# A change to a kernel

A Trainium2 kernel in Tile for eight cores. Each change is traced through the code before it is run; then its result is given, and at the end why.

## The inputs

From the reference program:

~~~python
kernel_name = 'mk_adaln_d1_jaxref_r8_361d2b'
~~~

The reference program's inputs, by name, type and shape, before any split over the cores:

~~~text
L0_attn_x: bfloat16 [2, 1024, 256]
L0_attn_wq: bfloat16 [256, 2048]
L0_attn_bq: bfloat16 [2048]
L0_attn_wkv: bfloat16 [256, 1024]
L0_attn_bkv: bfloat16 [1024]
L0_attn_wo: bfloat16 [2048, 256]
L0_ffn_gate_w: bfloat16 [8, 256]
L0_ffn_expert_w: bfloat16 [8, 256, 256]
L0_ffn_expert_b: bfloat16 [8, 256]
L0_c: bfloat16 [2, 256]
L0_wmod: bfloat16 [256, 1536]
~~~

## The kernel

This version passes the check below.

~~~python
import ml_dtypes
import numpy as np
import concourse.bass as bass
from concourse import mybir
BF = mybir.dt.bfloat16
F32 = mybir.dt.float32
ALU = mybir.AluOpType
ACT = mybir.ActivationFunctionType
T = 1024
E = 256
D = 128
NH = 4
SCALE = float(1.0 / np.sqrt(128.0))
EPS = 1e-5
RL_MIN = 1e-30
RL_MAX = 1e30
def input_shard_spec():
    grp = ("core_b", "hbm")
    return {
        "L0_attn_x": ("core_a", None, None),
        "L0_attn_wq": (None, grp),
        "L0_attn_bq": (grp,),
        "L0_attn_wkv": (None, grp),
        "L0_attn_bkv": (grp,),
        "L0_attn_wo": (grp, None),
        "L0_ffn_expert_w": (("core_a", "core_b", "hbm"), None, None),
    }
def _bf(a):
    return np.ascontiguousarray(a, dtype=np.float32).astype(ml_dtypes.bfloat16)
def _pe_t():
    pos = np.arange(T, dtype=np.float32)[:, None]
    i = np.arange(0, D, 2, dtype=np.float32)
    inv_freq = np.exp(-(np.log(np.float32(10000.0)) * i / np.float32(D))).astype(np.float32)
    ang = pos * inv_freq
    pe = np.zeros((T, D), dtype=np.float32)
    pe[:, 0::2] = np.sin(ang)
    pe[:, 1::2] = np.cos(ang)
    return _bf(pe.T)
def _sel():
    s = np.zeros((5, 128, 128), dtype=np.float32)
    for q in range(128):
        s[4, q, (q % 8) * 16 + q // 8] = 1.0
    for t in range(4):
        for k in range(128):
            b, i = k // 64, k % 16
            s[t, k, b * 64 + t * 16 + i] = 1.0
    return _bf(s.transpose(1, 0, 2))
def kernel(tc, ins, outs):
    nc = tc.nc
    x = ins["L0_attn_x"]
    wq, bq = ins["L0_attn_wq"], ins["L0_attn_bq"]
    wkv, bkv = ins["L0_attn_wkv"], ins["L0_attn_bkv"]
    wo = ins["L0_attn_wo"]
    gate_w, ew, eb = ins["L0_ffn_gate_w"], ins["L0_ffn_expert_w"], ins["L0_ffn_expert_b"]
    c, wmod = ins["L0_c"], ins["L0_wmod"]
    out = outs[0]
    pe_d = nc.inline_tensor(_pe_t(), name="pe_t")
    sel_d = nc.inline_tensor(_sel(), name="sel_t")
    with (
        tc.sbuf_pool(name="const", bufs=1) as cp,
        tc.sbuf_pool(name="work", bufs=2) as wp,
        tc.sbuf_pool(name="pp", bufs=14) as pp,
        tc.psum_pool(name="psS", bufs=3) as psS,
        tc.psum_pool(name="psO", bufs=1) as psO,
        tc.psum_pool(name="psM", bufs=2) as psM,
    ):
        V, S, P, G = nc.vector, nc.scalar, nc.tensor, nc.gpsimd
        x_sb = cp.tile([128, 8, E], BF, name="x_sb")
        x_res = cp.tile([128, 8, E], BF, name="x_res")
        c3 = cp.tile([3, E], BF, name="c3")
        wmod_sb = cp.tile([128, 2, 6 * E], BF, name="wmod_sb")
        wkv_sb = cp.tile([128, 2, 256], BF, name="wkv_sb")
        wq_sb = cp.tile([128, 2, 512], BF, name="wq_sb")
        peT = cp.tile([128, T], BF, name="peT")
        b6 = cp.tile([6, D], BF, name="b6")
        ew_sb = cp.tile([128, 2, E], BF, name="ew_sb")
        wo_sb = cp.tile([128, NH, E], BF, name="wo_sb")
        gw_sb = cp.tile([8, E], BF, name="gw_sb")
        eb_sb = cp.tile([8, E], BF, name="eb_sb")
        sel = cp.tile([128, 5, 128], BF, name="sel")
        ident = cp.tile([128, 128], BF, name="ident")
        ones_bf = cp.tile([128, 128], BF, name="ones_bf")
        eps_t = cp.tile([128, 1], F32, name="eps_t")
        warm = cp.tile([128, 512], BF, name="warm")
        s6 = cp.tile([128, 2, 8], BF, name="s6")
        sg = cp.tile([128, 2, 4], F32, name="sg")
        modT = cp.tile([128, 16, 4], F32, name="modT")
        ca1 = cp.tile([128, 2], F32, name="ca1")
        gT = cp.tile([128, 2, 2, 4], F32, name="gT")
        gc1 = cp.tile([128, 2, 2, 4], F32, name="gc1")
        gc2 = cp.tile([128, 2, 2, 4], F32, name="gc2")
        hT = [cp.tile([128, T], BF, name=f"hT{k}") for k in range(2)]
        mv = cp.tile([128, 8, 2], F32, name="mv")
        rstd = cp.tile([128, 8], F32, name="rstd")
        xn = cp.tile([128, 8, E], BF, name="xn")
        bT = cp.tile([128, 8], F32, name="bT")
        KT = cp.tile([128, T], BF, name="KT")
        QT = cp.tile([128, NH, T], BF, name="QT")
        rla = cp.tile([128, 8, NH], F32, name="rla")
        Va = cp.tile([128, 8, 130], BF, name="Va")
        wo_ga = cp.tile([128, NH, E], BF, name="wo_ga")
        gaR = cp.tile([128, E], BF, name="gaR")
        gwT = cp.tile([128, 2, 8], BF, name="gwT")
        gbR = cp.tile([128, E], F32, name="gbR")
        cbR = cp.tile([128, E], F32, name="cbR")
        sbR = cp.tile([128, E], F32, name="sbR")
        WeT = cp.tile([128, 8, 2, E], BF, name="WeT")
        ewT = cp.tile([128, 2, E], BF, name="ewT")
        PIECES = ((0, 4), (4, 3), (7, 1))
        pay = [cp.tile([128, n * E + 2 * (q == 7)], BF, name=f"pay{q}") for q, n in PIECES]
        rcv = [cp.tile([128, n * E + 2 * (q == 7)], BF, name=f"rcv{q}") for q, n in PIECES]
        fin = [cp.tile([128, 8, E], BF, name=f"fin{p}") for p in range(2)]
        mine = [cp.tile([128, E], BF, name=f"mine{p}") for p in range(2)]
        rcv_s = [cp.tile([128, 4 * E], BF, name=f"rcv_s{p}") for p in range(2)]
        fin_s = [cp.tile([128, 8, E], BF, name=f"fin_s{p}") for p in range(2)]
        mine_s = [cp.tile([128, E], BF, name=f"mine_s{p}") for p in range(2)]
        xb = x[0, :, :].rearrange("(n p) e -> p n e", p=128)
        wmod_r = wmod[:, :].rearrange("(k p) n -> p k n", p=128)
        with tc.collective(
            replica_groups=[list(range(8))],
            shared_outs=[WeT[:]] + [t[:] for t in rcv + fin + rcv_s + fin_s],
            sems=11,
        ) as cc, tc.manual_schedule():
            def all_gather(dst, src, sem):
                inc = cc.remote_dma_broadcast_einops(dst, src, remote_sem=sem, repeat="R p f -> S p R f")
                cc.wait_inc(sem, inc, acquire=[dst])
            def all_to_all(dst, src, sem):
                inc = cc.remote_dma_broadcast_einops(dst, src, remote_sem=sem, rearrange="R (S i) f -> S (R i) f")
                cc.wait_inc(sem, inc, acquire=[dst])
            S.preload_act_table_set("natural_log_exp_and_others")
            pid = nc.scalar.partition_id()
            nc.sync.dma_start(out=x_sb[:, 0:2, :], in_=xb[:, 0:2, :])
            nc.sync.dma_start(out=c3[1:3, :], in_=c[:, :])
            nc.sync.dma_start(out=x_sb[:, 2:4, :], in_=xb[:, 2:4, :])
            nc.scalar.dma_start(out=c3[0:1, :], in_=c[bass.ds(pid // 4, 1), :])
            nc.sync.dma_start(out=wmod_sb[:, :, 0:512], in_=wmod_r[:, :, 0:512])
            nc.sync.dma_start(out=wkv_sb[:], in_=wkv[:, :].rearrange("(k p) n -> p k n", p=128))
            nc.sync.dma_start(out=wq_sb[:], in_=wq[:, :].rearrange("(k p) n -> p k n", p=128))
            nc.sync.dma_start(out=peT[:, 0:512], in_=pe_d[:, 0:512])
            nc.sync.dma_start(out=x_sb[:, 4:8, :], in_=xb[:, 4:8, :])
            nc.sync.dma_start(out=wmod_sb[:, :, 512:768], in_=wmod_r[:, :, 512:768])
            nc.sync.dma_start(out=wo_sb[:], in_=wo[:, :].rearrange("(h p) n -> p h n", p=128))
            nc.sync.dma_start(out=peT[:, 512:1024], in_=pe_d[:, 512:1024])
            nc.sync.dma_start(out=sel[:], in_=sel_d[:])
            nc.sync.dma_start(out=ew_sb[:], in_=ew[0, :, :].rearrange("(k p) d -> p k d", p=128))
            nc.sync.dma_start(out=wmod_sb[:, :, 768:1536], in_=wmod_r[:, :, 768:1536])
            for n in range(8):
                nc.sync.dma_start(
                    out=x_res[:, n, :], in_=x[0, n * 128 : (n + 1) * 128, :].rearrange("(i s) e -> s i e", s=8)
                )
            G.memset(ones_bf[:], 1.0)
            G.memset(eps_t[:], EPS)
            G.affine_select(
                out=ident[:], in_=ones_bf[:], pattern=[[1, 128]], compare_op=ALU.is_equal, fill=0.0, base=0,
                channel_multiplier=-1,
            )
            nc.gpsimd.dma_start(out=b6[0:4, :], in_=bq[:].rearrange("(h p) -> h p", p=128))
            nc.gpsimd.dma_start(out=b6[4:6, :], in_=bkv[:].rearrange("(o p) -> o p", o=2))
            G.memset(Va[:, :, 128:130], 1.0)
            nc.gpsimd.dma_start(out=gw_sb[:], in_=gate_w[:, :])
            nc.gpsimd.dma_start(out=eb_sb[:], in_=eb[:, :])
            def warm_up(n, pool=psM, tag="m"):
                pw = pool.tile([128, 512], F32, tag=tag, name="ps_warm")
                for _ in range(n):
                    P.matmul(pw[:], lhsT=warm[:, 0:128], rhs=warm[:], start=True, stop=True)
            def mod_matmuls(lo, hi, pool=psM, tag="m"):
                psm = pool.tile([128, 512], F32, tag=tag, name="ps_mod")
                for ch in range(lo, hi):
                    for k in range(2):
                        P.matmul(
                            psm[:, (ch - lo) * 8 : (ch - lo) * 8 + 6],
                            lhsT=wmod_sb[:, k, ch * 128 : (ch + 1) * 128],
                            rhs=s6[:, k, 0:6],
                            start=(k == 0),
                            stop=(k == 1),
                        )
                v = psm[:, 0 : (hi - lo) * 8].rearrange("p (n c) -> p n c", c=8)
                hi_t = cp.tile([128, 8, 4], F32, name=f"modhi{lo}")
                V.tensor_copy(hi_t[:, 0 : hi - lo, 0:3], v[:, :, 0:3])
                return v, hi_t
            def mod_finish(lo, hi, v, hi_t):
                V.tensor_tensor(modT[:, lo:hi, 0:3], hi_t[:, 0 : hi - lo, 0:3], v[:, :, 3:6], ALU.add)
            reps = {}
            def rep_of(name, src, own=False):
                reps[name] = []
                for k in range(2):
                    t = cp.tile([128, 128], BF, name=f"rep_{name}{k}")
                    if own:
                        G.tensor_copy(t[:], src[:, k, 0:1].broadcast_to([128, 128]))
                    else:
                        G.tensor_copy(
                            t[:].rearrange("p (b m) -> p b m", b=2),
                            src[:, k, 1:3].unsqueeze(2).broadcast_to([128, 2, 64]),
                        )
                    reps[name].append(t)
            def row_of(name):
                psr = psM.tile([128, 512], F32, tag="m", name="ps_row")
                for k in range(2):
                    P.matmul(
                        psr[:, k * 128 : (k + 1) * 128], lhsT=reps[name][k][:], rhs=ident[:], start=True, stop=True
                    )
                return psr[:, 0:E]
            def stats(ns):
                sts = []
                for n in ns:
                    st = wp.tile([128, 6], F32, tag="st", bufs=4, name="st")
                    V.bn_stats(st[:], x_sb[:, n, :])
                    sts.append(st)
                for n, st in zip(ns, sts):
                    V.bn_aggr(mv[:, n, :], st[:])
            def rstd_of(dst, var):
                t1 = wp.tile([128, 8], F32, tag="lnv", name="lnv")
                n = dst.shape[1]
                S.activation(t1[:, 0:n], var, ACT.Ln, bias=eps_t[:])
                S.activation(dst, t1[:, 0:n], ACT.Exp, scale=-0.5)
            def normalise(n):
                V.tensor_scalar(
                    xn[:, n, :], x_sb[:, n, :], mv[:, n, 0:1], rstd[:, n : n + 1], ALU.subtract, ALU.mult
                )
            pst = {}
            def ln_transposes(n):
                hh = n // 4
                if n % 4 == 0:
                    for k in range(2):
                        pst[k] = psM.tile([128, 512], BF, tag="m", name=f"ps_t{k}")
                for k in range(2):
                    P.transpose(
                        pst[k][:, (n % 4) * 128 : (n % 4) * 128 + 128], xn[:, n, k * 128 : (k + 1) * 128], ident[:]
                    )
            def hT_evac(hh):
                cs = slice(hh * 512, (hh + 1) * 512)
                V.tensor_scalar(hT[0][:, cs], pst[0][:], ca1[:, 0:1], modT[:, 0, 0:1], ALU.mult, ALU.add)
                S.activation(hT[1][:, cs], pst[1][:], ACT.Identity, bias=modT[:, 1, 0:1], scale=ca1[:, 1:2])
            def evac_bias_pe(dst, ps, bias, cs, add):
                if add:
                    qb = wp.tile([128, 512], BF, tag="qb", bufs=3, name="qb")
                    S.activation(qb[:], ps[:], ACT.Identity, bias=bias)
                    eng = V if add == "dve" else G
                    return lambda: eng.tensor_tensor(dst, qb[:], peT[:, cs], ALU.add)
                V.scalar_tensor_tensor(dst, ps[:], bias, peT[:, cs], ALU.add, ALU.add)
                return lambda: None
            def k_proj(hh, add=None):
                cs = slice(hh * 512, (hh + 1) * 512)
                psk = psM.tile([128, 512], F32, tag="m", name="ps_k")
                for k in range(2):
                    P.matmul(psk[:], lhsT=wkv_sb[:, k, 0:128], rhs=hT[k][:, cs], start=(k == 0), stop=(k == 1))
                return evac_bias_pe(KT[:, cs], psk, bT[:, 4:5], cs, add)
            def q_proj(hh, h, add=None, pool=psS, tag="S"):
                cs = slice(hh * 512, (hh + 1) * 512)
                psq = pool.tile([128, 512], F32, tag=tag, name="ps_q")
                for k in range(2):
                    P.matmul(
                        psq[:], lhsT=wq_sb[:, k, h * 128 : (h + 1) * 128], rhs=hT[k][:, cs],
                        start=(k == 0), stop=(k == 1),
                    )
                return evac_bias_pe(QT[:, h, cs], psq, bT[:, h : h + 1], cs, add)
            def v_proj(hh):
                psv = psM.tile([128, 4, 128], F32, tag="m", name="ps_v")
                for n in range(4):
                    for k in range(2):
                        P.matmul(
                            psv[:, n, :],
                            lhsT=hT[k][:, hh * 512 + n * 128 : hh * 512 + (n + 1) * 128],
                            rhs=wkv_sb[:, k, 128:256],
                            start=(k == 0),
                            stop=(k == 1),
                        )
                S.copy(Va[:, hh * 4 : hh * 4 + 4, 0:128], psv[:])
            pts = {}
            acc_o = {}
            def s_unit(qt, kb):
                pss = psS.tile([128, 512], F32, tag="S", name="ps_s")
                P.matmul(
                    pss[:], lhsT=KT[:, kb * 128 : (kb + 1) * 128], rhs=QT[:, :, qt * 128 : (qt + 1) * 128],
                    start=True, stop=True,
                )
                pt = pp.tile([128, 512], BF, tag="P", name="pt")
                S.activation(pt[:], pss[:], ACT.Exp, scale=SCALE)
                if kb == qt:
                    dv = pt[:].rearrange("p (h q) -> p h q", h=NH)
                    G.affine_select(
                        out=dv, in_=dv, pattern=[[0, NH], [1, 128]], compare_op=ALU.is_ge, fill=0.0, base=0,
                        channel_multiplier=-1,
                    )
                pts[(qt, kb)] = pt
            def pv_unit(qt, kb, first, last):
                if first:
                    acc_o[0] = psO.tile([128, 512], F32, tag="oA", name="ps_oA")
                    acc_o[1] = psO.tile([128, 512], F32, tag="oB", name="ps_oB")
                pt = pts.pop((qt, kb))
                for h in range(NH):
                    P.matmul(
                        acc_o[h // 2][:, (h % 2) * 129 : (h % 2) * 129 + 129],
                        lhsT=pt[:, h * 128 : (h + 1) * 128],
                        rhs=Va[:, kb, 0:129],
                        start=(first and h % 2 == 0),
                        stop=last,
                        skip_group_check=True,
                    )
            at_of, aT_of = {}, {}
            def o_evac(qt, split=False):
                at, rls, ovs = [], [], []
                for i in range(2):
                    ov = acc_o[i][:, 0:258].rearrange("p (h c) -> p h c", h=2)
                    rl = rla[:, qt, 2 * i : 2 * i + 2]
                    V.reciprocal(rl, ov[:, :, 128])
                    rls.append(rl)
                    ovs.append(ov)
                for i in range(2):
                    t = wp.tile([128, 2, 128], BF, tag=f"at{i}", name="at")
                    if split and i == 1:
                        for h in range(2):
                            S.mul(t[:, h, :], ovs[i][:, h, 0:128], rls[i][:, h : h + 1])
                    else:
                        V.tensor_tensor(
                            t[:], ovs[i][:, :, 0:128], rls[i].unsqueeze(2).broadcast_to([128, 2, 128]), ALU.mult
                        )
                    at.append(t)
                at_of[qt] = at
            def o_transposes(qt, split=False):
                at = at_of.pop(qt)
                aT = [wp.tile([128, 2, 128], BF, tag=f"aT{i}", bufs=4, name="aT") for i in range(2)]
                if split:
                    for i in range(2):
                        psa = psM.tile([128, 2, 128], BF, tag="m", name="ps_at")
                        for h in range(2):
                            P.transpose(psa[:, h, :], at[i][:, h, :], sel[:, 4, :])
                        if i == 0:
                            V.tensor_scalar(aT[i][:], psa[:], bT[:, 5:6], None, ALU.add)
                        else:
                            S.activation(aT[i][:], psa[:], ACT.Identity, bias=bT[:, 5:6])
                else:
                    psa = psM.tile([128, NH, 128], BF, tag="m", name="ps_at")
                    for h in range(NH):
                        P.transpose(psa[:, h, :], at[h // 2][:, h % 2, :], sel[:, 4, :])
                    for i in range(2):
                        V.tensor_scalar(aT[i][:], psa[:, 2 * i : 2 * i + 2, :], bT[:, 5:6], None, ALU.add)
                aT_of[qt] = aT
            def out_proj(qt):
                aT = aT_of.pop(qt)
                piece = 0 if qt < 4 else 1 if qt < 7 else 2
                q0 = PIECES[piece][0]
                psp = psM.tile([128, 512], F32, tag="m", name="ps_p")
                for h in range(NH):
                    P.matmul(
                        psp[:, 0:E], lhsT=aT[h // 2][:, h % 2, :], rhs=wo_ga[:, h, :],
                        start=(h == 0), stop=(h == NH - 1),
                    )
                V.scalar_tensor_tensor(
                    pay[piece][:, (qt - q0) * E : (qt - q0 + 1) * E], x_res[:, qt, :], 0.25, psp[:, 0:E],
                    ALU.mult, ALU.add,
                )
            WOVEN, TAIL, SLOW = range(3)
            def moe(p, mode, src, mine, fin, sems):
                tail = mode == TAIL
                ps1 = psM.tile([128, 512], F32, tag="m", name="ps_x1")
                for t in range(4):
                    if tail and t == 3:
                        warm_up(1, psS, "S")
                    P.matmul(ps1[:, 0:E], lhsT=sel[:, t, :], rhs=src[t], start=(t == 0), stop=(t == 3))
                yield
                if tail:
                    warm_up(7, psS, "S")
                st = wp.tile([128, 6], F32, tag="st", bufs=4, name="st2")
                V.bn_stats(st[:], ps1[:, 0:E])
                mv2 = wp.tile([128, 2], F32, tag="mv2", name="mv2")
                V.bn_aggr(mv2[:], st[:])
                yield
                rs2 = wp.tile([128, 1], F32, tag="rs2", name="rs2")
                rstd_of(rs2[:], mv2[:, 1:2])
                xc = wp.tile([128, E], F32, tag="xc", name="xc")
                V.scalar_tensor_tensor(xc[:], ps1[:, 0:E], mv2[:, 0:1], cbR[:], ALU.subtract, ALU.mult)
                yield
                x1 = wp.tile([128, E], F32, tag="x1", name="x1")
                S.copy(x1[:], ps1[:, 0:E])
                h2 = wp.tile([128, E], BF, tag="h2", name="h2")
                V.scalar_tensor_tensor(h2[:], xc[:], rs2[:], sbR[:], ALU.mult, ALU.add)
                yield
                h2T = []
                for k in range(2):
                    pst2 = psM.tile([128, 128], BF, tag="m", name="ps_h2")
                    P.transpose(pst2[:], h2[:, k * 128 : (k + 1) * 128], ident[:])
                    t = wp.tile([128, 128], BF, tag=f"h2T{k}", name=f"h2T{k}")
                    if k == 0:
                        V.tensor_copy(t[:], pst2[:])
                    else:
                        S.copy(t[:], pst2[:])
                    h2T.append(t)
                yield
                psg = psM.tile([128, 512], F32, tag="m", name="ps_g")
                for k in range(2):
                    P.matmul(psg[:, 0:8], lhsT=h2T[k][:], rhs=gwT[:, k, :], start=(k == 0), stop=(k == 1))
                def y_mm(j):
                    if mode == WOVEN and j % 2 == 0:
                        psy = psO.tile([128, 512], F32, tag="acc", name="ps_y")
                    elif mode == WOVEN:
                        psy = psM.tile([128, 512], F32, tag="m", name="ps_y")
                    elif tail and j == 3:
                        psy = psO.tile([128, 512], F32, tag="oA", name="ps_y")
                    else:
                        psy = psS.tile([128, 512], F32, tag="S", name="ps_y")
                    for k in range(2):
                        P.matmul(
                            psy[:], lhsT=h2T[k][:], rhs=WeT[:, 2 * j : 2 * j + 2, k, :],
                            start=(k == 0), stop=(k == 1),
                        )
                    return psy
                psy = {}
                if tail:
                    for j in range(4):
                        psy[j] = y_mm(j)
                else:
                    psy[0] = y_mm(0)
                yield
                lg = wp.tile([128, 8], F32, tag="lg", name="lg")
                V.tensor_copy(lg[:], psg[:, 0:8])
                mx = wp.tile([128, 8], F32, tag="mx", name="mx")
                V.max(mx[:], lg[:])
                nm = wp.tile([128, 1], F32, tag="nm", name="nm")
                V.tensor_scalar(nm[:], mx[:, 0:1], -1.0, None, ALU.mult)
                ee = wp.tile([128, 8], F32, tag="ee", name="ee")
                S.activation(ee[:], lg[:], ACT.Exp, bias=nm[:])
                yield
                ww = wp.tile([128, 8], F32, tag="ww", name="ww")
                sm = wp.tile([128, 1], F32, tag="sm", name="sm")
                V.scalar_tensor_tensor(ww[:], lg[:], mx[:, 1:2], ee[:], ALU.is_ge, ALU.mult, accum_out=sm[:])
                wb = wp.tile([128, 8], BF, tag="wb", name="wb")
                G.tensor_copy(wb[:], ww[:])
                psw = psM.tile([128, 128], BF, tag="m", name="ps_w")
                wT = wp.tile([8, 128], BF, tag="wT", name="wT")
                t1 = wp.tile([128, E], F32, tag="t1", name="t1")
                if tail:
                    ys = [wp.tile([128, 2, E], BF, tag=f"ys{j}", name=f"ys{j}") for j in range(4)]
                    psb = psO.tile([128, 512], F32, tag="acc", name="ps_acc")
                    P.transpose(psw[0:8, :], wb[:], ident[:])
                    for j in range(4):
                        for i in range(2):
                            e = 2 * j + i
                            y = psy[j][:, i * E : (i + 1) * E]
                            if j % 2 == 0:
                                V.tensor_scalar(ys[j][:, i, :], y, ww[:, e : e + 1], None, ALU.mult)
                            else:
                                S.mul(ys[j][:, i, :], y, ww[:, e : e + 1])
                    V.tensor_copy(wT[:], psw[0:8, :])
                    V.reciprocal(sm[:], sm[:])
                    order = [(0, 0), (1, 0), (0, 1), (1, 1), (2, 0), (3, 0), (2, 1), (3, 1)]
                    for n, (j, i) in enumerate(order):
                        if n == 7:
                            P.matmul(psb[:, 0:E], lhsT=wT[:], rhs=eb_sb[:], start=False, stop=False)
                        P.matmul(psb[:, 0:E], lhsT=ident[:], rhs=ys[j][:, i, :], start=(n == 0), stop=(n == 7))
                    V.tensor_tensor(t1[:], psb[:, 0:E], gbR[:], ALU.mult)
                else:
                    acc = wp.tile([128, E], F32, tag="acc", name="acc")
                    def y_add(j):
                        for i in range(2):
                            e = 2 * j + i
                            y = psy[j][:, i * E : (i + 1) * E]
                            if e == 0:
                                V.tensor_scalar(acc[:], y, ww[:, 0:1], None, ALU.mult)
                            else:
                                V.scalar_tensor_tensor(acc[:], y, ww[:, e : e + 1], acc[:], ALU.mult, ALU.add)
                    y_add(0)
                    yield
                    P.transpose(psw[0:8, :], wb[:], ident[:])
                    V.tensor_copy(wT[:], psw[0:8, :])
                    psy[1] = y_mm(1)
                    y_add(1)
                    yield
                    psy[2] = y_mm(2)
                    y_add(2)
                    yield
                    psy[3] = y_mm(3)
                    yield
                    y_add(3)
                    V.reciprocal(sm[:], sm[:])
                    yield
                    psb = psM.tile([128, 512], F32, tag="m", name="ps_acc")
                    P.matmul(psb[:, 0:E], lhsT=wT[:], rhs=eb_sb[:], start=True, stop=True)
                    V.scalar_tensor_tensor(acc[:], psb[:, 0:E], 1.0, acc[:], ALU.mult, ALU.add)
                    yield
                    V.tensor_tensor(t1[:], acc[:], gbR[:], ALU.mult)
                V.scalar_tensor_tensor(mine[p][:], t1[:], sm[:], x1[:], ALU.mult, ALU.add)
                if tail:
                    for bb in range(2):
                        rows = slice(bb * 64, bb * 64 + 64)
                        all_gather(fin[p][rows, :, :], mine[p][rows, :], sems[bb])
                    for bb in range(2):
                        store(p, fin, nc.sync, bb, bb + 1)
                else:
                    all_gather(fin[p][:], mine[p][:], sems[0])
            def store(p, fin, eng, b0=0, b1=2):
                ov = out[b0:b1, p * 512 : (p + 1) * 512, :].rearrange("b (m r) e -> b m (r e)", r=8)
                eng.dma_start(out=ov, in_=fin[p][b0 * 64 : b1 * 64, :, :].rearrange("p r e -> p (r e)"))
            def slow_path():
                pay_s = cp.tile([128, 8 * E], BF, name="pay_s")
                maskw = cp.tile([128, 2 * T], F32, name="maskw")
                G.memset(maskw[:], 3.0e38)
                G.affine_select(
                    out=maskw[:], in_=maskw[:], pattern=[[-1, 2 * T]], compare_op=ALU.is_ge, fill=-3.0e38,
                    base=T - 128, channel_multiplier=1,
                )
                with tc.For_i(0, 8, 1) as qt:
                    aTs = [wp.tile([128, 128], BF, tag=f"aTs{h}", name="aTs") for h in range(NH)]
                    for h in range(NH):
                        sm_t = wp.tile([128, T], F32, tag="sm_t", name="sm_t")
                        for i in range(2):
                            pss = psS.tile([128, 512], F32, tag="S", name="ps_ss")
                            P.matmul(
                                pss[:], lhsT=QT[:, h, bass.ds(qt * 128, 128)], rhs=KT[:, i * 512 : (i + 1) * 512],
                                start=True, stop=True,
                            )
                            V.scalar_tensor_tensor(
                                sm_t[:, i * 512 : (i + 1) * 512], pss[:], SCALE,
                                maskw[:, bass.ds((7 - qt) * 128 + i * 512, 512)], ALU.mult, ALU.min,
                            )
                        nmx = wp.tile([128, 1], F32, tag="nmx", name="nmx")
                        V.tensor_reduce(nmx[:], sm_t[:], mybir.AxisListType.X, ALU.max, negate=True)
                        pb = wp.tile([128, T], BF, tag="pb", name="pb")
                        ls = wp.tile([128, 1], F32, tag="ls", name="ls")
                        S.activation(pb[:], sm_t[:], ACT.Exp, bias=nmx[:], accum_out=ls[:])
                        psp_t = psM.tile([128, 8, 128], BF, tag="m", name="ps_pt")
                        for kb in range(8):
                            P.transpose(psp_t[:, kb, :], pb[:, kb * 128 : (kb + 1) * 128], ident[:])
                        pT = wp.tile([128, 8, 128], BF, tag="pT", name="pT")
                        V.tensor_copy(pT[:], psp_t[:])
                        pso_s = psM.tile([128, 512], F32, tag="m", name="ps_os")
                        for kb in range(8):
                            P.matmul(
                                pso_s[:, 0:128], lhsT=pT[:, kb, :], rhs=Va[:, kb, 0:128], start=(kb == 0), stop=(kb == 7)
                            )
                        V.reciprocal(ls[:], ls[:])
                        at_s = wp.tile([128, 128], BF, tag="at_s", name="at_s")
                        V.tensor_scalar(at_s[:], pso_s[:, 0:128], ls[:], None, ALU.mult)
                        psa_s = psM.tile([128, 128], BF, tag="m", name="ps_as")
                        P.transpose(psa_s[:], at_s[:], sel[:, 4, :])
                        V.tensor_scalar(aTs[h][:], psa_s[:], bT[:, 5:6], None, ALU.add)
                    psp = psM.tile([128, 512], F32, tag="m", name="ps_ps")
                    for h in range(NH):
                        P.matmul(psp[:, 0:E], lhsT=aTs[h][:], rhs=wo_ga[:, h, :], start=(h == 0), stop=(h == NH - 1))
                    V.scalar_tensor_tensor(
                        pay_s[:, bass.ds(qt * E, E)], x_res[:, bass.ds(qt, 1), :].rearrange("p o e -> p (o e)"), 0.25,
                        psp[:, 0:E], ALU.mult, ALU.add,
                    )
                for p in range(2):
                    all_to_all(rcv_s[p][:], pay_s[:, p * 4 * E : (p + 1) * 4 * E], cc.sems[7 + p])
                for p in range(2):
                    src = [rcv_s[p][:, t * E : (t + 1) * E] for t in range(4)]
                    for _ in moe(p, SLOW, src, mine_s, fin_s, cc.sems[9 + p : 10 + p]):
                        pass
                    store(p, fin_s, nc.sync)
            V.memset(warm[:], 0.0)
            warm_up(6)
            psc = psM.tile([128, 512], BF, tag="m", name="ps_c")
            for k in range(2):
                P.transpose(psc[:, k * 4 : k * 4 + 3], c3[:, k * 128 : (k + 1) * 128], ident[0:3, 0:3])
            cv = psc[:, 0:8].rearrange("p (k c) -> p k c", k=2)[:, :, 0:3]
            warm_up(2, psS, "S")
            stats((0, 1))
            lnv0 = wp.tile([128, 8], F32, tag="lnv", name="lnv")
            S.activation(lnv0[:, 0:2], mv[:, 0:2, 1], ACT.Ln, bias=eps_t[:])
            S.activation(sg[:, :, 0:3], cv, ACT.Exp, scale=-1.0)
            S.activation(rstd[:, 0:2], lnv0[:, 0:2], ACT.Exp, scale=-0.5)
            sts = []
            for n in (2, 3):
                st = wp.tile([128, 6], F32, tag="st", bufs=4, name="st")
                V.bn_stats(st[:], x_sb[:, n, :])
                sts.append(st)
            V.tensor_scalar(sg[:, :, 0:3], sg[:, :, 0:3], 1.0, None, ALU.add)
            V.bn_aggr(mv[:, 2, :], sts[0][:])
            V.bn_aggr(mv[:, 3, :], sts[1][:])
            rstd_of(rstd[:, 2:4], mv[:, 2:4, 1])
            V.reciprocal(sg[:, :, 0:3], sg[:, :, 0:3])
            normalise(0)
            V.tensor_tensor(s6[:, :, 0:3], sg[:, :, 0:3], cv, ALU.mult)
            V.tensor_tensor(sg[:, :, 0:3], sg[:, :, 0:3], cv, ALU.mult)
            normalise(1)
            V.tensor_tensor(s6[:, :, 3:6], sg[:, :, 0:3], s6[:, :, 0:3], ALU.subtract)
            normalise(2)
            normalise(3)
            for n in range(2):
                ln_transposes(n)
            psm = psO.tile([128, 512], F32, tag="acc", name="ps_mod0")
            for ch in range(4):
                for k in range(2):
                    for j in range(2):
                        P.matmul(
                            psm[:, ch * 4 : ch * 4 + 3], lhsT=wmod_sb[:, k, ch * 128 : (ch + 1) * 128],
                            rhs=s6[:, k, j * 3 : j * 3 + 3], start=(k == 0 and j == 0), stop=(k == 1 and j == 1),
                        )
            pmv = psm[:, 0:16].rearrange("p (n c) -> p n c", c=4)
            V.tensor_scalar(ca1[:], pmv[:, 2:4, 0], 1.0, None, ALU.add)
            V.tensor_copy(modT[:, 0:2, 0:3], pmv[:, 0:2, 0:3])
            for n in range(2, 4):
                ln_transposes(n)
            hT_evac(0)
            psc2 = psO.tile([128, 512], BF, tag="oA", name="ps_c2")
            P.transpose(psc2[:, 0:6], b6[:, :], ident[0:6, 0:6])
            V.tensor_copy(bT[:, 0:6], psc2[:, 0:6])
            stats((4, 5))
            q_proj(0, 0)
            fk = k_proj(0, "dve")
            f1 = q_proj(0, 1, "pool")
            fk()
            f1()
            q_proj(0, 2)
            f3 = q_proj(0, 3, "dve", psO, "oB")
            f3()
            v_proj(0)
            stats((6, 7))
            def second_half():
                gsrc = modT[:, 4:16, :].rearrange("p (a b) c -> p a b c", a=2)[:, :, 0:2, 0:3]
                v, hi_t = mod_matmuls(4, 12, psO, "acc")
                yield
                rstd_of(rstd[:, 4:8], mv[:, 4:8, 1])
                mod_finish(4, 12, v, hi_t)
                yield
                normalise(4)
                normalise(5)
                V.tensor_scalar(gc1[:, :, :, 0:3], gsrc, 0.0, 2.0, ALU.is_ge, ALU.mult)
                yield
                ln_transposes(4)
                ln_transposes(5)
                normalise(6)
                normalise(7)
                V.tensor_scalar(gc1[:, :, :, 0:3], gc1[:, :, :, 0:3], -1.0, None, ALU.add)
                yield
                ln_transposes(6)
                ln_transposes(7)
                hT_evac(1)
                V.tensor_tensor(gc2[:, :, :, 0:3], gc1[:, :, :, 0:3], gsrc, ALU.mult)
                yield
                k_proj(1)
                V.scalar_tensor_tensor(
                    gT[:, :, :, 0:3], gc2[:, :, :, 0:3], 0.25, gc1[:, :, :, 0:3], ALU.max, ALU.mult
                )
                rep_of("ga", gT[:, 0], own=True)
                yield
                f = q_proj(1, 1, "pool")
                f()
                yield
                S.copy(gaR[:], row_of("ga"))
                f = q_proj(1, 3, "pool")
                f()
                rep_of("sb", modT[:, 6:8, :])
                yield
                q_proj(1, 0)
                yield
                q_proj(1, 2)
                v_proj(1)
                V.tensor_tensor(wo_ga[:], wo_sb[:], gaR[:].unsqueeze(1).broadcast_to([128, NH, E]), ALU.mult)
                rep_of("cb", modT[:, 8:10, :])
                rep_of("gb", gT[:, 1])
                yield
            def middle():
                psw = psM.tile([128, 2, E], BF, tag="m", name="ps_we")
                for ko in range(2):
                    for kd in range(2):
                        P.transpose(
                            psw[:, kd, ko * 128 : (ko + 1) * 128], ew_sb[:, ko, kd * 128 : (kd + 1) * 128], ident[:]
                        )
                S.copy(ewT[:], psw[:])
                all_gather(
                    WeT[:].rearrange("p r k f -> p r (k f)"), ewT[:].rearrange("p k f -> p (k f)"), cc.sems[0]
                )
                yield
                S.copy(sbR[:], row_of("sb"))
                yield
                S.activation(cbR[:], row_of("cb"), ACT.Identity, bias=1.0)
                yield
                S.copy(gbR[:], row_of("gb"))
                yield
                psg = psM.tile([128, 1024], BF, tag="m", name="ps_gw")
                for k in range(2):
                    P.transpose(psg[:, k * 8 : k * 8 + 8], gw_sb[:, k * 128 : (k + 1) * 128], ident[0:8, 0:8])
                V.tensor_copy(gwT[:], psg[:, 0:16].rearrange("p (k e) -> p k e", k=2))
                yield
            s_list = [(qt, kb) for qt in range(8) for kb in [qt] + list(range(qt))]
            p_list = [(qt, kb) for qt in range(8) for kb in list(range(qt)) + [qt]]
            LAG = 3
            NS = len(s_list)
            O_STEP = {0: 11, 1: 12, 2: 13, 3: 14}
            MOE0_AT = (18, 19, 20, 21, 22, 24, 25, 27, 29, 31, 33, 35, 36)
            seq, n = [], 0
            for m in range(len(p_list) + LAG):
                n = m - LAG
                if m < NS:
                    seq.append(("S", m))
                if n >= 0:
                    seq.append(("P", n))
            i = 0
            while i < len(seq) - 2:
                kind, idx = seq[i]
                if kind == "P" and idx > 0 and p_list[idx][0] != p_list[idx - 1][0] and seq[i + 1][0] == "S":
                    seq[i], seq[i + 1] = seq[i + 1], seq[i]
                    i += 1
                i += 1
            events = {}
            half = second_half()
            fillers = [half]
            moe0 = moe(0, WOVEN, [rcv[0][:, t * E : (t + 1) * E] for t in range(4)], mine, fin, cc.sems[4:5])
            step = -1
            for kind, idx in seq:
                if kind == "S":
                    step += 1
                    if s_list[idx] == (4, 4):
                        for _ in half:
                            pass
                        fillers = [middle()]
                    s_unit(*s_list[idx])
                    if step < LAG:
                        for f in fillers:
                            next(f, None)
                    continue
                qt, kb = p_list[idx]
                n = idx + LAG
                pv_unit(qt, kb, idx == 0 or p_list[idx - 1][0] != qt, kb == qt)
                if kb == qt and qt < 7:
                    o_evac(qt, split=True)
                    events.setdefault(n + 2, []).append(("T", qt))
                    events.setdefault(max(n + 4, O_STEP.get(qt, 0)), []).append(("O", qt))
                for what, q in events.pop(n, []):
                    if what == "T":
                        o_transposes(q)
                    else:
                        out_proj(q)
                        if q == 3:
                            all_to_all(rcv[0][:], pay[0][:], cc.sems[1])
                        if q == 6:
                            all_to_all(rcv[1][:], pay[1][:], cc.sems[2])
                for f in fillers:
                    next(f, None)
                if n in MOE0_AT:
                    next(moe0)
            assert not events
            o_evac(7, split=True)
            for f in fillers:
                for _ in f:
                    pass
            okc = cp.tile([128, 8 * NH], F32, name="okc")
            okb = cp.tile([128, 1], BF, name="okb")
            rlf = rla[:].rearrange("p q h -> p (q h)")
            V.tensor_scalar(okc[:], rlf, RL_MAX, None, ALU.is_le)
            V.scalar_tensor_tensor(okc[:], rlf, RL_MIN, okc[:], ALU.is_ge, ALU.mult, accum_out=okb[:])
            warm_up(2, psS, "S")
            o_transposes(7, split=True)
            pso = psO.tile([128, 512], F32, tag="oA", name="ps_ok")
            P.matmul(pso[:, 0:1], lhsT=ones_bf[:], rhs=okb[:], start=True, stop=True)
            V.tensor_scalar(
                pay[2][:, E : E + 2], pso[:, 0:1].broadcast_to([128, 2]), float(128 * 8 * NH), None, ALU.is_equal
            )
            warm_up(1, psS, "S")
            out_proj(7)
            all_to_all(rcv[2][:], pay[2][:], cc.sems[3])
            for _ in moe0:
                pass
            store(0, fin, nc.sync)
            warm_up(3, psS, "S")
            bad_t = cp.tile([1, 1], mybir.dt.int32, name="bad")
            src = [rcv[1][:, t * E : (t + 1) * E] for t in range(3)] + [rcv[2][:, 0:E]]
            for step, _ in enumerate(moe(1, TAIL, src, mine, fin, cc.sems[5:7])):
                if step == 5:
                    psf = psO.tile([128, 512], F32, tag="oB", name="ps_flag")
                    P.matmul(psf[0:1, 0:1], lhsT=rcv[2][:, E : E + 1], rhs=ones_bf[:, 0:1], start=True, stop=True)
            V.tensor_scalar(bad_t[:], psf[0:1, 0:1], 128.0, None, ALU.not_equal)
            bad = nc.values_load(bad_t[0:1, 0:1], min_val=0, max_val=1)
            with tc.If(bad > 0):
                slow_path()
~~~

## The check

Each version is built for the chip and then run in the instruction-level simulator with its race detector on. The run must end, and the outputs must be finite and agree with the reference within bounds. A version can fail by a data race, a semaphore race, a deadlock, NaN or inf, wrong values, a read of memory that it has not written, or a refusal by the build. The simulator fills memory that was never written with NaN and refuses most reads of bytes that still belong to an earlier tile. Tile gives a tile its slot at its first write; tiles of one tag take their slots in the order in which the code first writes them, while other ready work may be reordered; a deadlock over slots is found when the kernel is built.

## Change 1, to the kernel above

~~~diff
--- before.py
+++ after.py
@@ -218,54 +218,47 @@
                     xn[:, n, :], x_sb[:, n, :], mv[:, n, 0:1], rstd[:, n : n + 1], ALU.subtract, ALU.mult
                 )
             pst = {}
-            def ln_transposes(n):
-                hh = n // 4
-                if n % 4 == 0:
+            def ln_transposes(n, w, pool=psM, tags=("m", "m")):
+                if n % w == 0:
                     for k in range(2):
-                        pst[k] = psM.tile([128, 512], BF, tag="m", name=f"ps_t{k}")
+                        pst[k] = pool.tile([128, w * 128], BF, tag=tags[k], name=f"ps_t{k}")
+                c = (n % w) * 128
                 for k in range(2):
-                    P.transpose(
-                        pst[k][:, (n % 4) * 128 : (n % 4) * 128 + 128], xn[:, n, k * 128 : (k + 1) * 128], ident[:]
-                    )
-            def hT_evac(hh):
-                cs = slice(hh * 512, (hh + 1) * 512)
+                    P.transpose(pst[k][:, c : c + 128], xn[:, n, k * 128 : (k + 1) * 128], ident[:])
+            def hT_evac(cs, both=False):
                 V.tensor_scalar(hT[0][:, cs], pst[0][:], ca1[:, 0:1], modT[:, 0, 0:1], ALU.mult, ALU.add)
-                S.activation(hT[1][:, cs], pst[1][:], ACT.Identity, bias=modT[:, 1, 0:1], scale=ca1[:, 1:2])
-            def evac_bias_pe(dst, ps, bias, cs, add):
-                if add:
-                    qb = wp.tile([128, 512], BF, tag="qb", bufs=3, name="qb")
-                    S.activation(qb[:], ps[:], ACT.Identity, bias=bias)
-                    eng = V if add == "dve" else G
-                    return lambda: eng.tensor_tensor(dst, qb[:], peT[:, cs], ALU.add)
-                V.scalar_tensor_tensor(dst, ps[:], bias, peT[:, cs], ALU.add, ALU.add)
-                return lambda: None
-            def k_proj(hh, add=None):
-                cs = slice(hh * 512, (hh + 1) * 512)
-                psk = psM.tile([128, 512], F32, tag="m", name="ps_k")
-                for k in range(2):
-                    P.matmul(psk[:], lhsT=wkv_sb[:, k, 0:128], rhs=hT[k][:, cs], start=(k == 0), stop=(k == 1))
-                return evac_bias_pe(KT[:, cs], psk, bT[:, 4:5], cs, add)
-            def q_proj(hh, h, add=None, pool=psS, tag="S"):
-                cs = slice(hh * 512, (hh + 1) * 512)
-                psq = pool.tile([128, 512], F32, tag=tag, name="ps_q")
+                if both:
+                    V.tensor_scalar(hT[1][:, cs], pst[1][:], ca1[:, 1:2], modT[:, 1, 0:1], ALU.mult, ALU.add)
+                else:
+                    S.activation(hT[1][:, cs], pst[1][:], ACT.Identity, bias=modT[:, 1, 0:1], scale=ca1[:, 1:2])
+            def proj(cs, w, dst, bias, eng, pool, tag):
+                n = cs.stop - cs.start
+                ps = pool.tile([128, 512], F32, tag=tag, name="ps_qk")
                 for k in range(2):
                     P.matmul(
-                        psq[:], lhsT=wq_sb[:, k, h * 128 : (h + 1) * 128], rhs=hT[k][:, cs],
-                        start=(k == 0), stop=(k == 1),
+                        ps[:, 0:n], lhsT=w[:, k, :], rhs=hT[k][:, cs], start=(k == 0), stop=(k == 1 and eng == "dve")
                     )
-                return evac_bias_pe(QT[:, h, cs], psq, bT[:, h : h + 1], cs, add)
-            def v_proj(hh):
-                psv = psM.tile([128, 4, 128], F32, tag="m", name="ps_v")
-                for n in range(4):
+                if eng == "dve":
+                    V.scalar_tensor_tensor(dst, ps[:, 0:n], bias, peT[:, cs], ALU.add, ALU.add)
+                else:
+                    P.matmul(ps[:, 0:n], lhsT=ident[:], rhs=peT[:, cs], start=False, stop=True)
+                    S.activation(dst, ps[:, 0:n], ACT.Identity, bias=bias)
+            def k_proj(cs, eng, pool=psM, tag="m"):
+                proj(cs, wkv_sb[:, :, 0:128], KT[:, cs], bT[:, 4:5], eng, pool, tag)
+            def q_proj(cs, h, eng, pool=psS, tag="S"):
+                proj(cs, wq_sb[:, :, h * 128 : (h + 1) * 128], QT[:, h, cs], bT[:, h : h + 1], eng, pool, tag)
+            def v_proj(n0, n1, eng, pool=psM, tag="m"):
+                psv = pool.tile([128, n1 - n0, 128], F32, tag=tag, name="ps_v")
+                for n in range(n0, n1):
                     for k in range(2):
                         P.matmul(
-                            psv[:, n, :],
-                            lhsT=hT[k][:, hh * 512 + n * 128 : hh * 512 + (n + 1) * 128],
-                            rhs=wkv_sb[:, k, 128:256],
-                            start=(k == 0),
-                            stop=(k == 1),
+                            psv[:, n - n0, :], lhsT=hT[k][:, n * 128 : (n + 1) * 128], rhs=wkv_sb[:, k, 128:256],
+                            start=(k == 0), stop=(k == 1),
                         )
-                S.copy(Va[:, hh * 4 : hh * 4 + 4, 0:128], psv[:])
+                if eng == "dve":
+                    V.tensor_copy(Va[:, n0:n1, 0:128], psv[:])
+                else:
+                    S.copy(Va[:, n0:n1, 0:128], psv[:])
             pts = {}
             acc_o = {}
             def s_unit(qt, kb):
@@ -570,15 +563,11 @@
             V.bn_aggr(mv[:, 3, :], sts[1][:])
             rstd_of(rstd[:, 2:4], mv[:, 2:4, 1])
             V.reciprocal(sg[:, :, 0:3], sg[:, :, 0:3])
-            normalise(0)
             V.tensor_tensor(s6[:, :, 0:3], sg[:, :, 0:3], cv, ALU.mult)
             V.tensor_tensor(sg[:, :, 0:3], sg[:, :, 0:3], cv, ALU.mult)
+            V.tensor_tensor(s6[:, :, 3:6], sg[:, :, 0:3], s6[:, :, 0:3], ALU.subtract)
+            normalise(0)
             normalise(1)
-            V.tensor_tensor(s6[:, :, 3:6], sg[:, :, 0:3], s6[:, :, 0:3], ALU.subtract)
-            normalise(2)
-            normalise(3)
-            for n in range(2):
-                ln_transposes(n)
             psm = psO.tile([128, 512], F32, tag="acc", name="ps_mod0")
             for ch in range(4):
                 for k in range(2):
@@ -590,63 +579,70 @@
             pmv = psm[:, 0:16].rearrange("p (n c) -> p n c", c=4)
             V.tensor_scalar(ca1[:], pmv[:, 2:4, 0], 1.0, None, ALU.add)
             V.tensor_copy(modT[:, 0:2, 0:3], pmv[:, 0:2, 0:3])
-            for n in range(2, 4):
-                ln_transposes(n)
-            hT_evac(0)
-            psc2 = psO.tile([128, 512], BF, tag="oA", name="ps_c2")
+            ln_transposes(0, 2)
+            ln_transposes(1, 2)
+            qa, qb = slice(0, 256), slice(256, 512)
+            hT_evac(qa)
+            psc2 = psO.tile([128, 512], BF, tag="acc", name="ps_c2")
             P.transpose(psc2[:, 0:6], b6[:, :], ident[0:6, 0:6])
             V.tensor_copy(bT[:, 0:6], psc2[:, 0:6])
-            stats((4, 5))
-            q_proj(0, 0)
-            fk = k_proj(0, "dve")
-            f1 = q_proj(0, 1, "pool")
-            fk()
-            f1()
-            q_proj(0, 2)
-            f3 = q_proj(0, 3, "dve", psO, "oB")
-            f3()
-            v_proj(0)
-            stats((6, 7))
+            normalise(2)
+            normalise(3)
+            q_proj(qa, 0, "dve")
+            k_proj(qa, "act")
+            q_proj(qa, 1, "act")
+            q_proj(qa, 2, "dve")
+            ln_transposes(2, 2, psO, ("oA", "oB"))
+            ln_transposes(3, 2, psO, ("oA", "oB"))
+            q_proj(qa, 3, "act", psM, "m")
+            hT_evac(qb, both=True)
+            hh = slice(512, 1024)
             def second_half():
                 gsrc = modT[:, 4:16, :].rearrange("p (a b) c -> p a b c", a=2)[:, :, 0:2, 0:3]
+                q_proj(qb, 0, "dve", psO, "acc")
+                k_proj(qb, "act")
+                v_proj(0, 2, "dve")
+                yield
+                q_proj(qb, 1, "act")
+                q_proj(qb, 2, "dve")
+                q_proj(qb, 3, "act", psM, "m")
+                stats((4, 5))
+                yield
+                v_proj(2, 4, "act")
+                stats((6, 7))
+                rstd_of(rstd[:, 4:8], mv[:, 4:8, 1])
                 v, hi_t = mod_matmuls(4, 12, psO, "acc")
                 yield
-                rstd_of(rstd[:, 4:8], mv[:, 4:8, 1])
                 mod_finish(4, 12, v, hi_t)
-                yield
                 normalise(4)
                 normalise(5)
-                V.tensor_scalar(gc1[:, :, :, 0:3], gsrc, 0.0, 2.0, ALU.is_ge, ALU.mult)
-                yield
-                ln_transposes(4)
-                ln_transposes(5)
                 normalise(6)
                 normalise(7)
+                yield
+                V.tensor_scalar(gc1[:, :, :, 0:3], gsrc, 0.0, 2.0, ALU.is_ge, ALU.mult)
+                ln_transposes(4, 4)
+                ln_transposes(5, 4)
+                ln_transposes(6, 4)
+                ln_transposes(7, 4)
+                hT_evac(hh)
                 V.tensor_scalar(gc1[:, :, :, 0:3], gc1[:, :, :, 0:3], -1.0, None, ALU.add)
                 yield
-                ln_transposes(6)
-                ln_transposes(7)
-                hT_evac(1)
+                k_proj(hh, "dve")
                 V.tensor_tensor(gc2[:, :, :, 0:3], gc1[:, :, :, 0:3], gsrc, ALU.mult)
-                yield
-                k_proj(1)
                 V.scalar_tensor_tensor(
                     gT[:, :, :, 0:3], gc2[:, :, :, 0:3], 0.25, gc1[:, :, :, 0:3], ALU.max, ALU.mult
                 )
                 rep_of("ga", gT[:, 0], own=True)
-                yield
-                f = q_proj(1, 1, "pool")
-                f()
-                yield
+                q_proj(hh, 1, "act")
+                yield
+                q_proj(hh, 0, "dve")
+                rep_of("sb", modT[:, 6:8, :])
+                yield
+                q_proj(hh, 3, "act")
+                q_proj(hh, 2, "dve")
                 S.copy(gaR[:], row_of("ga"))
-                f = q_proj(1, 3, "pool")
-                f()
-                rep_of("sb", modT[:, 6:8, :])
-                yield
-                q_proj(1, 0)
-                yield
-                q_proj(1, 2)
-                v_proj(1)
+                yield
+                v_proj(4, 8, "act")
                 V.tensor_tensor(wo_ga[:], wo_sb[:], gaR[:].unsqueeze(1).broadcast_to([128, NH, E]), ALU.mult)
                 rep_of("cb", modT[:, 8:10, :])
                 rep_of("gb", gT[:, 1])
~~~

### Trace

**1. The diff, in order.**
- `ln_transposes` gains a width `w`, a pool and tags; it writes `pst[0]`, `pst[1]`.
- `hT_evac` takes a slice, and `both` puts both halves on the Vector engine.
- `evac_bias_pe` and its `qb` tile go. `proj` adds `peT` either on Vector or by a third matmul against `ident`.
- `k_proj` and `q_proj` take slices and `v_proj` takes `n0` and `n1`; all three take engine, pool and tag.
- The `s6` subtraction moves before `normalise(0)`; `normalise(2)`, `normalise(3)` move later.
- The first half is cut into `qa` (0:256) and `qb` (256:512), with `psc2` in `acc` and the second transposes in `oA`/`oB`.
- `second_half` takes over the `qb` projections, `v_proj(0, 2)`, `v_proj(2, 4)` and the stats, in nine stages.

**2. Names.** `qb` and `hh` are now slices in the kernel's scope, read by the generator `second_half`. Does a later line rebind them? The later loops use names such as `qt`, `kb`, `q`, `n`, `i`, `m`, `step` and `idx`, and none binds `qb` or `hh`, so both slices survive. In `ln_transposes`, `c` is local and hides the input `c` only there. No caller with an old signature is left; `slow_path` calls none of these helpers.

**3. Early Vector order.** `s6[0:3] = sg*cv`, `sg = sg*cv`, `s6[3:6] = sg - s6[0:3]` keep their order, so the split of the modulation is unchanged. `normalise(0)` and `normalise(1)` precede `ln_transposes(0, 2)`. `normalise(2)` and `normalise(3)` use `rstd[:, 2:4]`, written earlier by `rstd_of`, and are emitted before `ln_transposes(2, 2, ...)`. No read precedes its writer.

**4. `pst` bounds.** For n=0,1 with w=2, tiles are [128,256] BF and c is 0 then 128. For n=2, `n % 2 == 0` makes new tiles, after `hT_evac(qa)` has been emitted; n=3 writes 128:256. `hT_evac(qb)` reads 256 columns into 256:512. For n=4..7 with w=4, c is 0,128,256,384 in a 512-wide tile, and `hT_evac(hh)` writes 512:1024. Every column read was written. Several transposes share a bank, but nothing accumulates there, so cleared bits do no harm.

**5. The accumulation in `proj`.** On the "act" path the flags are start (k=0), neither (k=1, stop False), then `start=False, stop=True` with `ident`. `ident.T @ peT` is `peT[:, cs]`, [128,n], in the same region. The Trainium skill's PSUM page says a matmul without the first flag adds where bits are set; the k=0 matmul set them over these n columns, and each `ps_qk` has its own bank. Could another group clear them midway? The three matmuls are emitted back to back on one in-order queue, so nothing intervenes. The sum is fp32 and the bias follows, matching the removed addition without its bf16 rounding. The "dve" path stops at k=1 and adds bias and `peT`: one PSUM tensor, one SBUF tensor and a pointer scalar, which is legal.

**6. Slots before the loop.** The pools hold 3+2+3 = 8 banks. A cycle would need a tile whose last access is emitted after the write that wants the slot.
- `m`: `ps_warm` has no reader and `psc` has its last `cv` reads before `ln_transposes(0, 2)`. `pst` fills both slots and `hT_evac(qa)` follows before `k_proj(qa, "act")`.
- `acc`: `ps_mod0` is read by `ca1` and `modT` before `psc2` is written; `psc2` is read by `bT` before `q_proj(qb, 0, "dve", psO, "acc")`.
- `oA`/`oB`: the transposes of 2,3 are read by `hT_evac(qb, both=True)` before the first `pv_unit`. In between `q_proj(qa, 3, ...)` takes only `m`.
- `S`: each tile is evacuated right after its matmuls.

Each reader comes first.

**7. The woven loop: are operands written before their reads?** The sequence begins S0 S1 S2 S3 P0 S4 S5 P1 P2 S6 S7 P3 P4 S8 P5 S9 S10. Fillers advance after S0, S1, S2 and each P.
- S0 (0,0), S1 (1,1), S2 (1,0) need columns 0:256 of Q and K: all four heads and K are in `qa`, done.
- S0's stage writes Q0, K of `qb` and Va 0,1; S1's stage writes Q1,2,3 of `qb`; S2's stage writes Va 2,3.
- S3 is (2,2), the first use of 256:384: four heads and K are already emitted.
- P0 (0,0) needs `Va[:, 0]`, written after S0. P5 (2,2) needs `Va[:, 2]`, written after S2.
- S10 is (4,4); stages 4 to 9 run at P0..P5, and the drain follows. Columns 512:1024 of Q and K and Va 4..7 come from stages 6 to 9.

The suspicion that a split Q reaches an early score unit too late closes at S1's stage.

**8. Slots inside the stages.** `mod_matmuls(4, 12, psO, "acc")` in stage 3 follows Vector's evacuation of Q0. Its last read, `mod_finish`, comes in stage 4 at P0; S3 and P0 between them use `S`, `oA`, `oB`, not `acc`. In stage 5 the two `m` tiles of tokens 4..7 are both written and evacuated. `o_transposes(0)` falls at n=5, before that trip's filler, and takes one `m` slot it evacuates itself. Stage 8 evacuates Q3 and Q2 before continuing to `row_of("ga")`, whose `m` slot is then read by the copy. No tile is held across a want for its own slot.

**9. Statistics and gates.** `stats((4, 5))` in stage 2 and `stats((6, 7))` in stage 3 precede `rstd_of(rstd[:, 4:8], ...)`; each call makes two `st` tiles against four slots, and each is read in the call. `mod_finish` writes `modT` 4..11 before `gc1` reads 4,5,10,11. `gc1` is made, lowered by 1, used for `gc2`, then both for `gT`, then `rep_of("ga")` in stage 6. `row_of("ga")` is in stage 8 and `wo_ga` in stage 9, at P5 (n=8); the first `out_proj` is at n=11. `cb` and `gb` replicas exist before `middle()` reads them.

**10. Operands and removed waits.** Vector and Scalar read PSUM and write SBUF only; Pool loses its additions and touches no PSUM. The new `V.tensor_copy` writes `Va[:, 0:2, 0:128]` from a [128,2,128] tile; columns 128:130 still come from the memset. The removed `qb` tile had no other reader. Semaphores and collectives are untouched.

**11. Weighing.** The riskiest new access is S3's read of QT and KT at 256:384, closed by `q_proj(qb, 3, "act", psM, "m")` one trip earlier. The next is the third accumulating matmul, closed by its contiguous group in its own bank. No fault is found, so a pass is expected.

Verdict before the run: it passes the check (chance of passing: 91 in 100).

### Result

The version passed the check.

## Why change 1 passed

A near version deadlocked:

~~~text
concourse.bass_interp.DeadlockException: Deadlock detected!
Tile ps_at_452 (needed by I-453, InstMatmult from kernel.py::328) is waiting for a slot of tag 'm' of pool 'psM' (bufs=2); all of that tag's slots are held by ps_t0_433, ps_t1_434.
If the tiles on a line above must be live at the same time, raise bufs= for their tag or give some of them another tag.
Core 0, ins I-454, InstMatmult from kernel.py::328 deadlocked waiting for instruction I-453, InstMatmult from kernel.py::328 to start in instruction I-454
Core 0, ins I-455, InstMatmult from kernel.py::328 deadlocked waiting for instruction I-453, InstMatmult from kernel.py::328 to start in instruction I-455
[cut]
~~~

From that version to this one:

~~~diff
--- before.py
+++ after.py
@@ -617,11 +617,10 @@
                 normalise(4)
                 normalise(5)
-                yield
                 normalise(6)
                 normalise(7)
+                yield
                 V.tensor_scalar(gc1[:, :, :, 0:3], gsrc, 0.0, 2.0, ALU.is_ge, ALU.mult)
                 ln_transposes(4, 4)
                 ln_transposes(5, 4)
-                yield
                 ln_transposes(6, 4)
                 ln_transposes(7, 4)
@@ -635,6 +634,6 @@
                 )
                 rep_of("ga", gT[:, 0], own=True)
-                yield
                 q_proj(hh, 1, "act")
+                yield
                 q_proj(hh, 0, "dve")
                 rep_of("sb", modT[:, 6:8, :])
~~~

The easiest place to break is the pair of `m` tiles made by `ln_transposes(4, 4)`. That call takes both slots of `psM`, and they free only after `hT_evac(hh)`.

The loop runs `events` before `next(f, None)`. `P0` (qt 0) falls at n=3, so `o_transposes(0)` is emitted at n=5 and wants one `m` slot, ahead of that trip's filler.

In the near version, stage 5 (run at `P1`, n=4) ended with a `yield` between `ln_transposes(5, 4)` and `ln_transposes(6, 4)`. Both slots were then held when `ps_at` was wanted at n=5, while the last transposes and `hT_evac(hh)` waited in stage 6. The message names `ps_t0_433` and `ps_t1_434` as holders and `ps_at_452` as the waiter.

Here that `yield` is gone, and the one that followed `normalise(5)` stands after `normalise(7)`. Stage 5 writes all four token blocks and runs `hT_evac(hh)` in the same trip, so both readers precede `o_transposes(0)`.

The deciding point is queue order on the Tensor engine: the missing transposes into the two held tiles are emitted after `I-453`, and the message shows later matmuls waiting for `I-453` to start. The order of emission and the count of two come from the code, and the message agrees with both.

On a chip. No chip run of this version is shown, and a pass in the simulator leaves that open.

The trace in hindsight. The forecast was right. Step 8 decided it: stage 5 evacuates both `m` tiles, and `o_transposes(0)` "falls at n=5, before that trip's filler". The near version's message confirms that this order carries the risk.

Step 6 is false in "`S`: each tile is evacuated right after its matmuls": the `ps_warm` of `warm_up(2, psS, "S")` has no reader.

Step 11 is false in "one trip earlier": `q_proj(qb, 3, "act", psM, "m")` runs in the stage after S1, and S2 stands between, so it is two score units before S3. That step also ranks S3's read as the riskiest, while the near failure lay in the slots.

The pass settles in the simulator the split score reads and the third accumulating matmul.

To carry over. When a generator woven into a loop holds every slot of a tag, check each `yield` between the tiles' first write and their last read against the other users of that tag which the loop emits before it resumes the generator.
